# A change to a kernel

A Trainium2 kernel in raw Bass. Each change is traced through the code before it is run; then its result is given, and at the end why.

## The inputs

From the reference program:

~~~python
kernel_name = 'mk_adaln_ffn_d1_seqx_r8_3f3190'
~~~

The reference program's inputs, by name, type and shape:

~~~text
x: float32 [8, 256, 128]
cond_8: float32 [8, 8]
L0_cond_skill_gate: float32 [8, 128, 512]
L0_cond_skill_up: float32 [8, 128, 512]
L0_cond_skill_down: float32 [8, 512, 128]
L0_cond_shared_gate: float32 [128, 512]
L0_cond_shared_up: float32 [128, 512]
L0_cond_shared_down: float32 [512, 128]
L0_ffn_shared_w1: float32 [256, 128]
L0_ffn_shared_w2: float32 [128, 256]
L0_ffn_expert_w1: float32 [8, 256, 128]
L0_ffn_expert_w2: float32 [8, 128, 256]
L0_ffn_router_w: float32 [8, 128]
L0_ffn_ln_gamma: float32 [128]
L0_ffn_ln_beta: float32 [128]
~~~

## The kernel

This version passes the check below. Parts that the changes do not touch are left out, as marked.

~~~python
from contextlib import ExitStack
import concourse.bass as bass
from concourse import mybir
P = 128
ALU = mybir.AluOpType
ACT = mybir.ActivationFunctionType
F32 = mybir.dt.float32
F16 = mybir.dt.float16
U32 = mybir.dt.uint32
AX = mybir.AxisListType.X
WS = 256.0
LN_EPS = 1e-5
MIN_SCALE = 1e-5
def span(start, size):
    return slice(start, start + size) if isinstance(start, int) else bass.ds(start, size)
def moe_adaln_ffn(nc, x, cond, g_w, u_w, d_w, sg_w, su_w, sd_w, fs1, fs2, fe1, fe2, router, gamma, beta, out):
    B, S, D = x.shape
    E, _, I = g_w.shape
    NE, F, _ = fe1.shape
    assert (B, S, D, E, I, NE, F) == (8, 256, P, 8, 512, 8, 256)
    T = B * S
    BT = 2 * S
    NB = T // BT
    NT = BT // P
    NJ = S // P
    W = 3 * I
    SH = E
    NF = NE + 1
    FC = F // P
    K2 = 2
    F2_DVE = 8
    DOWN_LAG = 3
    SHQ = 2 * B
    NQ = SHQ + 4 * B
    PARTS = [(0, NT), (NT, NT), (2 * NT, NT), (3 * NT, NJ), (3 * NT + NJ, NJ)]
    TT = NB * NT
    X_PIECES = [(0, NJ), (NJ, NJ), (NT, NT), (2 * NT, NT), (3 * NT, NT)]
    X_BY_STEP = {0: 1, 2: 2, 4: 3, 8: 4, 12: 5}
    X_BESIDE = {0: 1, 2: 2, 5: 3, 9: 4}
    SPLIT_PARTS = [[] for _ in range(3)] + [[(k // 3, k % 3) for k in (2 * s, 2 * s + 1)] for s in range(12)] + [[]]
    STATISTICS_AT = [(1, 3), (2, 2), (3, 2)]
    NORM_AT = [(1, 6), (2, 4), (3, 4)]
    FEATURES_AT = [(2, 0), (2, 5), (3, 6)]
    LOGITS_AT = [(2, 1), (2, 6), (3, 7)]
    NG = 2
    G0 = [0, 2 * NT]
    GN = [2 * NT, NT + NJ]
    GP = [2, 4]
    GT = [n + NE - 1 for n in GN]
    DN = TT - NJ
    RUNS = [[3, 3, 2], [3, 3]]
    PIECES = [(0, 0, 3), (0, 3, 6), (0, 6, 8), (1, 8, 10), (1, 10, 12), (1, 12, 13), (1, 13, 14)]
    TILE_UNITS = [(0, 0, 4), (0, 4, 4), (0, 8, 4), (0, 12, 3), (1, 0, 4), (1, 4, 3), (1, 7, 3), (1, 10, 3)]
    assert all(sum(n for g, _, n in TILE_UNITS if g == h) == GT[h] for h in range(NG))
    UNITS = ([("shared", n) for n in range(3)] + [("tiles", j) for j in range(4)] + [("shared", 3)]
             + [("tiles", j) for j in range(4, 8)] + [("dense", d) for d in range(NE // 2)])
    TU = [UNITS.index(("tiles", j)) for j in range(len(TILE_UNITS))]
    LAST_SHARED = UNITS.index(("shared", NB - 1))
    SPLITS = [u for u, (kind, _) in enumerate(UNITS) if kind != "dense"]
    RING = [u for u in SPLITS if u != LAST_SHARED]
    sorted_dram = [nc.dram_tensor(f"sorted_scratch{g}", (GT[g] * P, D), F32, kind="Internal").ap() for g in range(NG)]
    routed_dram = [nc.dram_tensor(f"routed_scratch{g}", (GT[g] * P, D), F32, kind="Internal").ap() for g in range(NG)]
    with ExitStack() as ctx:
        def sb(name, shape, dt=F32):
            return ctx.enter_context(nc.sbuf_tensor(name, shape, dt))
        def sem(name):
            return ctx.enter_context(nc.semaphore(name))
        def group_units(g):
            return [j for j, (h, _, _) in enumerate(TILE_UNITS) if h == g]
# ... lines 70 to 72 left out
        earlier = sb("earlier", [P, P], F16)
# ... lines 74 to 91 left out
        SH_SLOT = 4
        SLOTS = [3, 1, 0, 2, SH_SLOT, 3, 1, 0]
# ... lines 94 to 97 left out
        at = NF * F + NF * F // 2
# ... lines 99 to 129 left out
        shared = sb("shared", [P, T])
# ... lines 131 to 138 left out
        h_all = sb("h_all", [P, T])
# ... lines 140 to 165 left out
        hsT = [sb(f"hsT{r}", [P, BT]) for r in range(2)]
        routed = sb("routed", [P, TT, D])
        def bank(name):
            return ctx.enter_context(nc.psum_tensor(name, [P, 512], F32))
# ... lines 170 to 176 left out
        ps_y = [ps_gate[1], ps_up[1]]
        ps_hT = ps_out
# ... lines 179 to 239 left out
        w2_done = sem("w2_done")
        hs_in = [sem(f"hs_in{j}") for j in range(len(TILE_UNITS))]
        ht_done = sem("ht_done")
        ht_taken = sem("ht_taken")
        hx_hi = sem("hx_hi")
        hx_done = sem("hx_done")
        z_done = sem("z_done")
        silu_done = sem("silu_done")
        y_done = sem("y_done")
        y_taken = sem("y_taken")
        dense_step = sem("dense_step")
        gates_done = sem("gates_done")
        y_stored = [sem(f"y_stored{g}") for g in range(NG)]
        gate_tanh = sem("gate_tanh")
        gstep = sem("gstep")
        prob_done = sem("prob_done")
        out_ready = sem("out_ready")
        out_stored = sem("out_stored")
        block = ctx.enter_context(nc.Block())
        def w_cols(e, part, col):
            return span(e * (2 * W) + (part * W + col), P)
        def raw_cols(slot, part):
            return region[:, span(slot * W + part * I, I)]
        def raw_down(slot):
            return raw_cols(slot, 2).rearrange("p (c d) -> p c d", d=D)
        def w_hi(e, col, size):
            return span(e * (2 * W) + col, size)
        def w_lo(e, col, size):
            return span(e * (2 * W) + (W + col), size)
        def spread(ap, n):
            return ap.unsqueeze(2).broadcast_to([P, ap.shape[1], n])
        def over_rows(ap, n):
            return ap.unsqueeze(1).broadcast_to([P, n, ap.shape[1]])
        def part_cols(part):
            first, tiles = PARTS[part]
            return [(first + t, slice((first + t) % NT * P, ((first + t) % NT + 1) * P)) for t in range(tiles)]
        def c_tile(t):
            return c_sb[:, t % (2 * NT) * P:(t % (2 * NT) + 1) * P]
        def unit_rows(j):
            _, first, tiles = TILE_UNITS[j]
            return slice(first * P, (first + tiles) * P)
        def hx_of(u):
            return hx_last if u == LAST_SHARED or UNITS[u][0] == "dense" else hx16[RING.index(u) % 2]
        def split_no(u):
            return SPLITS.index(u if UNITS[u][0] != "dense" else LAST_SHARED)
        @block.sync
        def _(sp):
            def load_x(n):
                first, tiles = X_PIECES[n]
                b, nb = first // NJ, tiles // NJ
                sp.dma_start(x_tok[:, first * P:(first + tiles) * P].rearrange("p (b r) -> p b r", b=nb),
                             x[b:b + nb].rearrange("b (p j) d -> p b (j d)", j=NJ)).then_inc(x_in[n], 16)
            def load_expert(e):
                slot, done = SLOTS[e], expert_in[e % 2]
                if e >= 2:
                    sp.wait_ge(done, 48 * (e // 2))
                users = [at for at in range(e) if SLOTS[at] == slot]
                if users:
                    sp.wait_ge(wlo_done, users[-1] + 1)
                if slot == SH_SLOT:
                    sp.wait_ge(shared_split, 2)
                sp.dma_start(raw_cols(slot, 0), g_w[e]).then_inc(done, 16)
                sp.dma_start(raw_cols(slot, 1), u_w[e]).then_inc(done, 16)
                sp.dma_start(raw_down(slot), d_w[e].rearrange("(c p) d -> p c d", p=P)).then_inc(done, 16)
# ... lines 304 to 336 left out
            def load_sorted(j):
                g, _, n = TILE_UNITS[j]
                for r, n_run in enumerate(RUNS[g]):
                    sp.wait_ge(scattered[g][r], 16 * n_run)
                sp.dma_start(hs_sb[j][:, 0:n, :],
                             sorted_dram[g][unit_rows(j)].rearrange("(i p) d -> p i d", p=P)).then_inc(hs_in[j], 16)
            def store_routed(j):
                g, _, n = TILE_UNITS[j]
                sp.wait_ge(y_taken, TU[j] + 1)
                sp.dma_start(routed_dram[g][unit_rows(j)].rearrange("(i p) d -> p i d", p=P),
                             y_sb[j][:, 0:n, :]).then_inc(y_stored[g], 16)
# ... lines 348 to 350 left out
            for j in group_units(1):
                load_sorted(j)
            for j in range(len(TILE_UNITS)):
                store_routed(j)
            def store(first, n, ready, count):
                sp.wait_ge(ready, count)
                sp.dma_start(out[first:first + n].rearrange("b (p j) d -> p b (j d)", j=NJ),
                             x_tok[:, first * S:(first + n) * S].rearrange("p (b r) -> p b r", b=n)
                             ).then_inc(out_stored, 16)
            store(0, 3, out_ready, 2)
            store(3, 1, out_ready, 3)
            store(4, 1, out_ready, 4)
            store(B - 1, 1, y_taken, len(UNITS))
            store(5, 1, out_ready, 5)
            store(6, 1, out_ready, 7)
            sp.wait_ge(out_stored, 16 * 6)
        @block.tensor
        def _(pe):
            def gate_up(Q, e):
                half, batch = Q % 2, Q // 2 if Q < SHQ else (Q - SHQ) // 4
                xs = slice(batch * S, (batch + 1) * S)
                for bank_, base, used, done in ((ps_gate[half], 0, gelu_done, gate_done),
                                                (ps_up[half], I, prod_done, gu_done)):
                    if Q >= 2:
# ... lines 375 to 377 left out
                    for m in range(2):
                        col = base + (2 * half + m) * P
                        dst = bank_[:, m * S:(m + 1) * S]
                        pe.matmul(dst, w16[:, w_cols(e, 0, col)], x16[:, 0, xs], start=True, stop=False)
                        pe.matmul(dst, w16[:, w_cols(e, 0, col)], x16[:, 1, xs], start=False, stop=False)
                        last = pe.matmul(dst, w16[:, w_cols(e, 1, col)], x16[:, 0, xs], start=False, stop=True)
                    last.then_inc(done, 1)
            def down_shared(Q):
# ... lines 386 to 397 left out
                last.then_inc(down_done, 1)
            def down(Q, e):
                batch, first, final = (Q - SHQ) // 4, Q % 4 == 0, Q % 4 == 3
                if first:
                    if batch < 2:
                        pe.wait_ge(shared_taken, B + batch - 1)
                    else:
                        pe.wait_ge(out_taken, batch - 1)
                pe.wait_ge(alo_done, Q - SHQ + 1)
                for t in range(NJ):
                    dst = ps_out[batch % 2][:, t * P:(t + 1) * P]
                    for m in range(2):
                        col = 2 * I + (2 * (Q % 2) + m) * P
                        hi, lo = (a16[:, Q % 4, part, m * S + t * P:m * S + (t + 1) * P] for part in range(2))
                        pe.matmul(dst, hi, w16[:, w_cols(e, 0, col)], start=first and t == m == 0, stop=False)
                        pe.matmul(dst, hi, w16[:, w_cols(e, 1, col)], start=False, stop=False)
                        last = pe.matmul(dst, lo, w16[:, w_cols(e, 0, col)], start=False, stop=final and t == m == 1)
                last.then_inc(down_done, 1)
            def x_transpose(n):
                pe.wait_ge(x_in[n], 16)
                if n >= 2:
                    pe.wait_ge(xlo_done, n - 1)
                first, tiles = X_PIECES[n]
                for t in range(tiles):
                    last = pe.transpose(x_bank[n][:, t * P:(t + 1) * P],
                                        x_tok[:, (first + t) * P:(first + t + 1) * P], ident[:, :])
                last.then_inc(xt_done, 1)
            def to_features(part, bank_free, count):
                pe.wait_ge(norm_done, part + 1)
                pe.wait_ge(bank_free, count)
                for t, cols in part_cols(part):
                    last = pe.transpose(ps_b[:, cols], norm[:, t, :], ident[:, :])
                last.then_inc(t2_done, 1)
            def logits(part):
                at = PARTS[part][0] % NT * P
                pe.wait_ge(h_done, part + 1)
                for i, (t, _) in enumerate(part_cols(part)):
                    last = pe.matmul(ps_b[:, at + i * NE:at + (i + 1) * NE], h_all[:, t * P:(t + 1) * P],
                                     routerT[:, :], start=True, stop=True)
                last.then_inc(logits_done, 1)
            def second_weights(k, bank_, bank_free, count):
                pe.wait_ge(bank_free, count)
                for f in range(2 * k, min(2 * k + 2, NF)):
                    if f < F2_DVE:
                        pe.wait_ge(wq_dve, f + 1)
                    else:
                        pe.wait_ge(wq_pool, f - F2_DVE + 1)
                    for c in range(FC):
                        last = pe.transpose(bank_[:, (f % 2) * F + c * P:(f % 2) * F + (c + 1) * P],
                                            f2_raw[:, f * F + c * P:f * F + (c + 1) * P], ident[:, :])
                last.then_inc(w2t_done, 1)
            def ranks(g):
                pe.wait_ge(chosen_done, GP[g])
                wide = (GN[g] + 1) * NE
                picks = chosen_e[g][:, :, :].rearrange("p t e -> p (t e)")
                pe.matmul(ps_b[:, 0:wide], earlier[:, :], picks, start=True, stop=False)
                for s in range(1, GN[g] + 1):
                    last = pe.matmul(ps_b[:, s * NE:wide], ones[:, :], picks[:, 0:wide - s * NE], start=False,
                                     stop=s == GN[g])
                last.then_inc(rank_done, 1)
            def chosen(m):
                at = (m // 2) * 8 + m % 2
                return pe.value_load(top_i[0:1, at:at + 1], min_val=0, max_val=E - 1)
            def warm_up(n):
                for _ in range(n):
                    pe.matmul(ps_out[1][:, 0:2 * P], zeros16[:, 0:P], zeros16[:, :], start=True, stop=True)
# ... lines 464 to 482 left out
            for Q in range(SHQ, NQ):
# ... lines 484 to 506 left out
                else:
                    down(Q - DOWN_LAG, experts[Q - DOWN_LAG])
            def sorted_T(j):
                n = TILE_UNITS[j][2]
                pe.wait_ge(hs_in[j], 16)
                if j >= 2:
                    pe.wait_ge(ht_taken, j - 1)
                else:
                    pe.wait_ge(out_taken, B - 1 + j)
                for t in range(n):
                    last = pe.transpose(ps_hT[j % 2][:, t * P:(t + 1) * P], hs_sb[j][:, t, :], ident[:, :])
                last.then_inc(ht_done, 1)
            tile_experts = {}
            def experts_of(g):
                pe.wait_ge(tiles_ready, g + 1)
                _, tile_experts[g] = nc.values_load_multi_w_load_instructions(
                    tile_e[g][0:1, :], engines=[mybir.EngineType.PE], min_val=1, max_val=NE, bass_reorder=False,
                    skip_runtime_bounds_check_because="tile_tables takes the minimum of a count and NE - 1, and adds 1")
            def tile_expert(j, t):
                g, first, _ = TILE_UNITS[j]
                return tile_experts[g][first + t]
            def first_layer(u):
                kind, at = UNITS[u]
                hx = hx_of(u)
                pe.wait_ge(hx_done, split_no(u) + 1)
                if kind == "shared":
                    pe.wait_ge(tern_in[0], 16 * FC)
                else:
                    pe.wait_ge(tern_in[1], 16 * FC * NE)
                for k in range(2):
                    if u == 0:
                        pe.wait_ge((gelu_done, prod_done)[k], NQ - 1)
                    else:
                        pe.wait_ge(silu_done, 2 * u + k - 1)
                    if kind == "shared":
                        for part in range(2):
                            last = pe.matmul(ps_z[k][:, :], tern1T[:, k * P:(k + 1) * P], hx[:, part, :],
                                             start=part == 0, stop=part == 1)
                    elif kind == "dense":
                        f = 2 * at + k + 1
                        for c in range(FC):
                            for part in range(2):
                                last = pe.matmul(ps_z[k][:, c * S:(c + 1) * S],
                                                 tern1T[:, f * F + c * P:f * F + (c + 1) * P], hx[:, part, S:2 * S],
                                                 start=part == 0, stop=part == 1)
                    else:
                        for t in range(2 * k, min(2 * k + 2, TILE_UNITS[at][2])):
                            for c in range(FC):
                                w = tern1T[:, bass.ds(tile_expert(at, t) * F + c * P, P)]
                                col = (t % 2) * F + c * P
                                for part in range(2):
                                    last = pe.matmul(ps_z[k][:, col:col + P], w, hx[:, part, t * P:(t + 1) * P],
                                                     start=part == 0, stop=part == 1)
                    last.then_inc(z_done, 1)
            def second_layer(u):
                kind, at = UNITS[u]
                pe.wait_ge(w2_done, 1 if kind == "shared" else 5)
                if u < 2:
                    pe.wait_ge((gelu_done, prod_done)[u], NQ)
                else:
                    pe.wait_ge(y_taken, u - 1)
                pe.wait_ge(silu_done, 2 * u + 2)
                for t in range(TILE_UNITS[at][2] if kind == "tiles" else NT):
                    for c in range(FC):
                        if kind == "shared":
                            s = s_sb[(2 * u + c) % 4][:, t * P:(t + 1) * P]
                            w = w2q[:, c * P:(c + 1) * P]
                        elif kind == "dense":
                            s = s_sb[(2 * u + t // NJ) % 4][:, c * S + t % NJ * P:c * S + (t % NJ + 1) * P]
                            f = 2 * at + t // NJ + 1
                            w = w2q[:, f * F + c * P:f * F + (c + 1) * P]
                        else:
                            col = (t % 2) * F + c * P
                            s = s_sb[(2 * u + t // 2) % 4][:, col:col + P]
                            w = w2q[:, bass.ds(tile_expert(at, t) * F + c * P, P)]
                        last = pe.matmul(ps_y[u % 2][:, t * P:(t + 1) * P], s, w, start=c == 0, stop=c == FC - 1)
                last.then_inc(y_done, 1)
            first_layer(0)
            down(NQ - 3, experts[NQ - 3])
            down(NQ - 2, experts[NQ - 2])
            first_layer(1)
            down(NQ - 1, experts[NQ - 1])
            to_features(3, ldif_done, 3)
            sorted_T(0)
            second_layer(0)
            logits(3)
            first_layer(2)
            sorted_T(1)
            ranks(1)
            second_layer(1)
            experts_of(0)
            for u in range(TU[0], len(UNITS)):
                if u == LAST_SHARED:
                    sorted_T(4)
                if u == TU[7] + 1:
                    second_layer(u - 1)
                first_layer(u)
                if u == LAST_SHARED:
                    experts_of(1)
                    sorted_T(5)
                elif u + 2 in TU[2:4] + TU[6:]:
                    sorted_T(TU.index(u + 2))
                if u == TU[1]:
                    to_features(4, slots_ready, 2)
                if u == TU[2]:
                    logits(4)
                if u != TU[7] + 1:
# ... lines 614 to 616 left out
        def _(act):
# ... lines 618 to 623 left out
            def shared_hi(part):
                act.wait_ge(shared_in[part], 16)
                act.activation(w16[:, w_hi(SH, part * I, I)], raw_cols(SH_SLOT, part), ACT.Copy,
                               scale=WS).then_inc(whi_done, 1)
            def x_hi(n):
                act.wait_ge(xt_done, n + 1)
                first, tiles = X_PIECES[n]
                act.activation(x16[:, 0, first * P:(first + tiles) * P], x_bank[n][:, 0:tiles * P],
                               ACT.Copy).then_inc(xhi_done, 1)
            def expert_hi(e, part):
                act.wait_ge(expert_in[e % 2], 48 * (e // 2 + 1))
                act.activation(w16[:, w_hi(e, part * I, I)], raw_cols(SLOTS[e], part), ACT.Copy,
                               scale=WS).then_inc(whi_done, 1)
            def gelu(Q):
                act.wait_ge(gate_done, Q + 1)
                if Q >= 2:
                    act.wait_ge(prod_done, Q - 1)
                act.activation(g_sb[:, Q % 2, :], ps_gate[Q % 2][:, :], ACT.Gelu_apprx_tanh,
                               scale=1.0 / WS).then_inc(gelu_done, 1)
            def act_part_hi(Q):
                act.wait_ge(prod_done, Q + 1)
                act.wait_ge(down_done, Q - 3)
                act.activation(a16[:, Q % 4, 0, :], a_sb[:, Q % 2, :], ACT.Copy).then_inc(ahi_done, 1)
# ... lines 647 to 649 left out
            def take_shared(b):
                act.wait_ge(down_done, 2 * b + 2)
                act.activation(shared[:, b * S:(b + 1) * S], ps_out[b % 2][:, 0:S], ACT.Copy,
                               scale=1.0 / WS).then_inc(shared_taken, 1)
# ... lines 654 to 665 left out
            def abs_sums(f):
                if f >= 1:
                    act.wait_ge(abs_done, f)
                for c in range(FC):
                    act.activation(abs_junk[:, c * P:(c + 1) * P], f1_raw[:, (f * FC + c) * P:(f * FC + c + 1) * P],
                                   ACT.Abs, scale=1.0 / D, accum_out=sums[:, 3 * f + c:3 * f + c + 1])
                act.activation(abs_junk[:, F:2 * F], f2_raw[:, f * F:(f + 1) * F], ACT.Abs, scale=1.0 / F,
                               accum_out=sums[:, 3 * f + FC:3 * f + FC + 1]).then_inc(abs_done, 1)
            def second_weights(k, bank_):
                cols = slice(2 * k * F, min(2 * k + 2, NF) * F)
                act.wait_ge(w2t_done, k + 1)
                act.activation(w2q[:, cols], bank_[:, 0:cols.stop - cols.start], ACT.Copy).then_inc(w2_done, 1)
            def normalise(part):
                act.wait_ge(rstd_done, part + 1)
                for t, _ in part_cols(part):
                    last = act.activation(norm[:, t, :], c_tile(t), ACT.Identity,
                                          bias=shift[:, t % NT:t % NT + 1], scale=rstd[:, t % NT:t % NT + 1])
                last.then_inc(norm_done, 1)
            def features(part):
                first, tiles = PARTS[part]
                act.wait_ge(t2_done, part + 1)
                act.activation(h_all[:, first * P:(first + tiles) * P],
                               ps_b[:, first % NT * P:(first % NT + tiles) * P], ACT.Identity, bias=beta_sb[:, :],
                               scale=gamma_sb[:, :]).then_inc(h_done, 1)
# ... lines 690 to 694 left out
            for Q in range(SHQ, NQ):
# ... lines 696 to 719 left out
                if (i, q) in FEATURES_AT:
                    features(FEATURES_AT.index((i, q)))
            def sorted_features(j):
                n = TILE_UNITS[j][2] * P
                act.wait_ge(ht_done, j + 1)
                if j >= 2:
                    act.wait_ge(hx_done, split_no(TU[j - 2]) + 1)
                act.activation(hsT[j % 2][:, 0:n], ps_hT[j % 2][:, 0:n], ACT.Identity, bias=beta_sb[:, :],
                               scale=gamma_sb[:, :]).then_inc(ht_taken, 1)
            def silu(u):
                kind, at = UNITS[u]
                if u >= 2:
                    act.wait_ge(y_done, u - 1)
                if kind == "tiles":
                    g, first, n = TILE_UNITS[at]
                    act.wait_ge(tile_scales, g + 1)
                for k in range(2):
                    dst = s_sb[(2 * u + k) % 4]
                    act.wait_ge(z_done, 2 * u + k + 1)
                    if kind == "shared":
                        last = act.activation(dst[:, :], ps_z[k][:, :], ACT.Silu, scale=scales[:, k:k + 1])
                    elif kind == "dense":
                        for c in range(FC):
                            f = 2 * at + k + 1
                            last = act.activation(dst[:, c * S:(c + 1) * S], ps_z[k][:, c * S:(c + 1) * S], ACT.Silu,
                                                  scale=scales[:, 3 * f + c:3 * f + c + 1])
                    else:
                        for t in range(2 * k, min(2 * k + 2, n)):
                            for c in range(FC):
                                col = (t % 2) * F + c * P
                                last = act.activation(dst[:, col:col + P], ps_z[k][:, col:col + P], ACT.Silu,
                                                      scale=tile_scale[g][:, c, first + t:first + t + 1])
                    last.then_inc(silu_done, 1)
            act.activation(abs_junk[:, 0:NT], neg_half[:, :], ACT.Silu)
            act.wait_ge(thr_done, NF)
            silu(0)
            act_part_hi(NQ - 1)
            normalise(3)
            features(3)
            sorted_features(0)
            silu(1)
            normalise(4)
            silu(2)
            sorted_features(1)
            for u in range(TU[0], len(UNITS)):
                silu(u)
                if u == TU[1]:
                    features(4)
                if u == TU[5]:
                    act.wait_ge(ldif_done, len(PARTS))
                    act.activation(lth[:, :, :], ldif[:, :, :], ACT.Tanh, scale=0.5).then_inc(gate_tanh, 1)
                if u + 2 in TU[2:]:
                    sorted_features(TU.index(u + 2))
        @block.vector
        def _(dve):
            def weight_lo(e, slot, part):
                return dve.scalar_tensor_tensor(out=w16[:, w_lo(e, part * I, I)], in0=raw_cols(slot, part),
                                                scalar=WS, in1=w16[:, w_hi(e, part * I, I)],
                                                op0=ALU.mult, op1=ALU.subtract)
            def x_lo(n):
                dve.wait_ge(xhi_done, n + 1)
                first, tiles = X_PIECES[n]
                cols = slice(first * P, (first + tiles) * P)
                dve.tensor_tensor(x16[:, 1, cols], x_bank[n][:, 0:tiles * P], x16[:, 0, cols],
                                  ALU.subtract).then_inc(xlo_done, 1)
# ... lines 785 to 790 left out
            def choose_experts(b):
                dve.max(top_v[:, b, :], cond_sb[:, b, :]).then_inc(pick, 1)
                dve.wait_ge(pick, 2 * b + 1)
                dve.max_index(top_i[:, b * 8:(b + 1) * 8], top_v[:, b, :], cond_sb[:, b, :]).then_inc(pick, 1)
            def product(Q, weight):
                dst = a32[:, Q % 4, :] if Q < SHQ else a_sb[:, Q % 2, :]
                dve.wait_ge(gelu_done, Q + 1)
                dve.wait_ge(gu_done, Q + 1)
                if 4 <= Q < SHQ:
                    dve.wait_ge(down_done, Q - 3)
                if Q >= SHQ + 2:
                    dve.wait_ge(alo_done, Q - SHQ - 1)
                dve.scalar_tensor_tensor(out=dst, in0=g_sb[:, Q % 2, :], scalar=weight,
                                         in1=ps_up[Q % 2][:, :], op0=ALU.mult, op1=ALU.mult).then_inc(prod_done, 1)
            def act_part_lo(Q):
                dve.wait_ge(ahi_done, Q - SHQ + 1)
                dve.wait_ge(down_done, Q - 3)
                dve.tensor_tensor(a16[:, Q % 4, 1, :], a_sb[:, Q % 2, :], a16[:, Q % 4, 0, :],
                                  ALU.subtract).then_inc(alo_done, 1)
# ... lines 810 to 832 left out
            def take_batch(b):
                n = b // 2
                dve.wait_ge(down_done, SHQ + 4 * b + 4)
                if n >= 2:
                    dve.wait_ge(norm_done, n - 1)
                dve.scalar_tensor_tensor(out=c_sb[:, b % 4 * S:(b % 4 + 1) * S], in0=ps_out[b % 2][:, 0:S],
                                         scalar=1.0 / (WS * WS), in1=shared[:, b * S:(b + 1) * S],
                                         op0=ALU.mult, op1=ALU.add).then_inc(out_taken, 1)
            def statistics(part):
                first, tiles = PARTS[part]
                cols = slice(first % NT, first % NT + tiles)
                dve.wait_ge(out_taken, (first + tiles) // NJ)
                for t, _ in part_cols(part):
                    last = dve.bn_stats(stats[:, t % NT, :], c_tile(t))
                last.then_inc(stats_done, 1)
                dve.wait_ge(stats_done, 2 * part + 1)
                for t, _ in part_cols(part):
                    last = dve.bn_aggr(mean_var[:, t % NT, :], stats[:, t % NT, :])
                last.then_inc(stats_done, 1)
                dve.wait_ge(stats_done, 2 * part + 2)
                if part >= 1:
                    dve.wait_ge(rstd_done, min(part, 3))
                dve.tensor_scalar(var_e[:, cols], mean_var[:, cols, 1], LN_EPS, None, ALU.add)
                dve.tensor_scalar(neg_mean[:, cols], mean_var[:, cols, 0], -1.0, None, ALU.mult).then_inc(var_done, 1)
            def choose(part):
                first, n = PARTS[part]
                at = first % NT * P
                lg = ps_b[:, at:at + n * NE].rearrange("p (t e) -> p t e", e=NE)
                mine = ldif[:, first:first + n, :]
                if first >= DN:
                    picks = dense_e[:, :, :]
                else:
                    g = int(first >= G0[1])
                    picks = chosen_e[g][:, first - G0[g]:first - G0[g] + n, :]
                dve.wait_ge(logits_done, part + 1)
                dve.tensor_reduce(lmax[:, 0:n], lg, AX, ALU.max).then_inc(lmax_done, 1)
                dve.wait_ge(lmax_done, part + 1)
                dve.tensor_tensor(mine, lg, spread(lmax[:, 0:n], NE), ALU.subtract).then_inc(ldif_done, 1)
                dve.wait_ge(ldif_done, part + 1)
                dve.scalar_tensor_tensor(out=score[:, 0:n, :], in0=mine, scalar=0.0, in1=rank_desc[:, 0:n, :],
                                         op0=ALU.is_ge, op1=ALU.mult).then_inc(score_done, 1)
                dve.wait_ge(score_done, part + 1)
                dve.tensor_reduce(smax[:, 0:n], score[:, 0:n, :], AX, ALU.max).then_inc(smax_done, 1)
                dve.wait_ge(smax_done, part + 1)
                dve.tensor_tensor(picks, score[:, 0:n, :], spread(smax[:, 0:n], NE),
                                  ALU.is_equal).then_inc(chosen_done, 1)
            SS = 10
            def sort(g):
                n = GN[g]
                picks = chosen_e[g][:, 0:n, :]
                rank = ps_b[:, 0:n * NE].rearrange("p (t e) -> p t e", e=NE)
                count = ps_b[:, n * NE:(n + 1) * NE]
                dve.wait_ge(sort_const, 1)
                dve.wait_ge(rank_done, g + 1)
                dve.tensor_tensor(over[:, :, 0:n], spread(count, n), tile_start[:, :, 0:n],
                                  ALU.is_gt).then_inc(sstep, 1)
                dve.wait_ge(sstep, SS * g + 1)
                dve.tensor_reduce(n_tiles[:, :], over[:, :, 0:n], AX, ALU.add).then_inc(sstep, 1)
                dve.wait_ge(sstep, SS * g + 2)
                dve.tensor_tensor(n_below[:, :, :], over_rows(n_tiles[:, :], NE), below_e[:, :, :],
                                  ALU.mult).then_inc(sstep, 1)
                dve.wait_ge(sstep, SS * g + 3)
                dve.tensor_reduce(first_tile[:, :], n_below[:, :, :], AX, ALU.add).then_inc(sstep, 1)
                dve.wait_ge(sstep, SS * g + 4)
                dve.tensor_tensor(end_tile[:, :], first_tile[:, :], n_tiles[:, :], ALU.add)
                dve.scalar_tensor_tensor(out=place[:, 0:n, :], in0=over_rows(first_tile[:, :], n), scalar=float(P),
                                         in1=rank, op0=ALU.mult, op1=ALU.add).then_inc(sstep, 1)
                dve.wait_ge(sstep, SS * g + 5)
                dve.tensor_tensor(place[:, 0:n, :], place[:, 0:n, :], picks, ALU.mult).then_inc(sstep, 1)
                dve.wait_ge(sstep, SS * g + 6)
                dve.tensor_reduce(slot_f[:, 0:n], place[:, 0:n, :], AX, ALU.add).then_inc(sstep, 1)
                dve.wait_ge(sstep, SS * g + 7)
                dve.tensor_scalar(slot_u[g][:, :], slot_f[:, 0:n], 0.0, None, ALU.add).then_inc(slots_ready, 1)
            def tile_tables(g):
                tiles = GT[g]
# ... lines 908 to 917 left out
                dve.wait_ge(thr_done, NF)
                for c in range(FC):
                    last = dve.tensor_tensor(tile_sc[:, c, 0:tiles, :], tile_is[:, 0:tiles, :],
                                             over_rows(of_expert[:, :, c], tiles), ALU.mult)
                last.then_inc(sstep, 1)
                dve.wait_ge(sstep, SS * g + 10)
                for c in range(FC):
                    last = dve.tensor_reduce(tile_scale[g][:, c, :], tile_sc[:, c, 0:tiles, :], AX, ALU.add)
                last.then_inc(tile_scales, 1)
            def split(u):
                kind, at = UNITS[u]
                dst, no = hx_of(u), split_no(u)
                if kind == "shared":
                    n, src = BT, h_all[:, at * BT:(at + 1) * BT]
                    dve.wait_ge(h_done, len(PARTS) if u == LAST_SHARED else at + 1)
                else:
                    n = TILE_UNITS[at][2] * P
                    src = hsT[at % 2][:, 0:n]
                    dve.wait_ge(ht_taken, at + 1)
                if u in RING and RING.index(u) >= 2:
                    dve.wait_ge(z_done, 2 * RING[RING.index(u) - 2] + 2)
                dve.tensor_copy(dst[:, 0, 0:n], src).then_inc(hx_hi, 1)
                dve.wait_ge(hx_hi, no + 1)
                dve.tensor_tensor(dst[:, 1, 0:n], src, dst[:, 0, 0:n], ALU.subtract).then_inc(hx_done, 1)
            def add_shared(u):
                n = UNITS[u][1]
                mine = x_tok[:, n * BT:(n + 1) * BT]
                dve.wait_ge(y_done, u + 1)
                dve.tensor_tensor(mine, ps_y[u % 2][:, :], mine, ALU.add).then_inc(y_taken, 1)
            def take_routed(u):
                j = UNITS[u][1]
                n = TILE_UNITS[j][2]
                dve.wait_ge(y_done, u + 1)
                dve.tensor_copy(y_sb[j][:, 0:n, :].rearrange("p i d -> p (i d)"),
                                ps_y[u % 2][:, 0:n * P]).then_inc(y_taken, 1)
            def add_dense(u):
                d = UNITS[u][1]
                dve.wait_ge(gates_done, 1)
                dve.wait_ge(y_done, u + 1)
                dve.wait_ge(y_taken, u)
                for k in range(2):
                    for t in range(NJ):
                        mine = x_tok[:, (DN + t) * P:(DN + t + 1) * P]
                        y = ps_y[u % 2][:, (k * NJ + t) * P:(k * NJ + t + 1) * P]
                        last = dve.scalar_tensor_tensor(out=mine, in0=y, scalar=gate[:, t, 2 * d + k:2 * d + k + 1],
                                                        in1=mine, op0=ALU.mult, op1=ALU.add)
                    if k == 0:
                        last.then_inc(dense_step, 1)
                        dve.wait_ge(dense_step, d + 1)
                last.then_inc(y_taken, 1)
            def round_second(f):
                two = slice(3 * f + FC, 3 * f + 3)
                f2 = f2_raw[:, f * F:(f + 1) * F]
                dve.wait_ge(thr_done, f + 1)
                for sign, (dst, op) in enumerate(((above2, ALU.is_gt), (below2, ALU.is_lt))):
                    last = dve.tensor_scalar(dst[:, :], f2, halves[:, sign, two], scales[:, two], op, ALU.mult)
                last.then_inc(second_dve, 1)
                dve.wait_ge(second_dve, f + 1)
                dve.tensor_tensor(f2, above2[:, :], below2[:, :], ALU.subtract).then_inc(wq_dve, 1)
                dve.wait_ge(wq_dve, f + 1)
            seconds = [(0, 3), (0, 5), (0, 7), (1, 1), (1, 4), (1, 7), (2, 3), (2, 5)]
            dve.wait_ge(pick, 2 * B + 2)
            for Q in range(SHQ, NQ):
# ... lines 981 to 987 left out
                if (i, q) == (3, 5):
                    split(1)
                if (i, q) in STATISTICS_AT:
                    statistics(STATISTICS_AT.index((i, q)))
                if (i, q) in LOGITS_AT[:2]:
                    choose(LOGITS_AT.index((i, q)))
                if (i, q) == (3, 4):
                    tile_tables(0)
                if (i, q) == (2, 4):
                    split(0)
                if (i, q) == (3, 0):
                    sort(0)
                if q == 6:
                    take_batch(2 * i)
                if (i, q) == (3, 6):
                    statistics(3)
                if (i, q) in seconds:
                    round_second(seconds.index((i, q)))
            def take(u):
                kind, _ = UNITS[u]
                if kind == "tiles":
                    take_routed(u)
                elif kind == "shared":
                    add_shared(u)
                else:
                    add_dense(u)
            act_part_lo(NQ - 1)
            choose(2)
            split(2)
            take_batch(B - 1)
            statistics(4)
            split(TU[0])
            choose(3)
            take(0)
            sort(1)
            split(TU[1])
            take(1)
            take(2)
            def routing():
                dve.wait_ge(gate_tanh, 1)
                dve.tensor_scalar(lden[:, :, :], lth[:, :, :], -1.0, 1.0, ALU.mult, ALU.add).then_inc(gstep, 1)
                dve.wait_ge(gstep, 1)
                dve.reciprocal(lden[:, :, :], lden[:, :, :]).then_inc(gstep, 1)
                dve.wait_ge(gstep, 2)
# ... lines 1032 to 1037 left out
                dve.wait_ge(prob_done, 1)
                dve.wait_ge(chosen_done, len(PARTS))
                dve.tensor_tensor(gate[:, :, :], dense_e[:, :, :], spread(prob[:, DN:TT], NE),
                                  ALU.mult).then_inc(gates_done, 1)
            def finish(k):
                _, first, last_tile = PIECES[k]
                dve.wait_ge(gathered[k], 16 * (last_tile - first))
                for t in range(first, last_tile):
                    mine = x_tok[:, t * P:(t + 1) * P]
                    last = dve.scalar_tensor_tensor(out=mine, in0=routed[:, t, :], scalar=prob[:, t:t + 1], in1=mine,
                                                    op0=ALU.mult, op1=ALU.add)
                last.then_inc(out_ready, 1)
            for u in range(TU[0], len(UNITS)):
                kind, at = UNITS[u]
                if u + 2 in SPLITS:
                    split(u + 2)
                if u == TU[1]:
                    tile_tables(1)
                if u == TU[4]:
                    choose(4)
                if u == TU[6]:
                    routing()
                take(u)
                if kind == "dense" and at == 0:
                    finish(0)
                    finish(1)
                elif kind == "dense" and at < 3:
                    finish(at + 1)
            for k in range(4, len(PIECES)):
                finish(k)
        @block.gpsimd
        def _(pool):
            pool.memset(zeros[:, :], 0.0).then_inc(zeros_done, 1)
            pool.memset(ident[:, :], 0.0).then_inc(const_step, 1)
            pool.wait_ge(const_step, 1)
            pool.affine_select(out=ident[:, :], in_=ident[:, :], compare_op=ALU.not_equal, fill=1.0, base=0,
                               pattern=[[-1, P]], channel_multiplier=1).then_inc(const_step, 1)
            pool.wait_ge(const_step, 2)
# ... lines 1076 to 1097 left out
            def round_first(f):
                all3 = slice(3 * f, 3 * f + 3)
                pool.wait_ge(abs_done, f + 1)
                pool.tensor_scalar(scales[:, all3], sums[:, all3], MIN_SCALE, None, ALU.max).then_inc(tstep, 1)
                pool.wait_ge(tstep, 2 * f + 1)
                for sign in range(2):
# ... lines 1104 to 1116 left out
            def round_second(f):
                two = slice(3 * f + FC, 3 * f + 3)
                f2 = f2_raw[:, f * F:(f + 1) * F]
                for sign, (dst, op) in enumerate(((above2p, ALU.is_gt), (below2p, ALU.is_lt))):
                    last = pool.tensor_scalar(dst[:, :], f2, halves[:, sign, two], scales[:, two], op, ALU.mult)
                last.then_inc(second_pool, 1)
                pool.wait_ge(second_pool, f - F2_DVE + 1)
                pool.tensor_tensor(f2, above2p[:, :], below2p[:, :], ALU.subtract).then_inc(wq_pool, 1)
                pool.wait_ge(wq_pool, f - F2_DVE + 1)
            def deviation(part):
                first, tiles = PARTS[part]
                cols = slice(first % NT, first % NT + tiles)
                pool.wait_ge(var_done, part + 1)
                if part >= 1:
                    pool.wait_ge(norm_done, min(part, 3))
                pool.tensor_tensor(rstd[:, cols], var_e[:, cols], neg_half[:, cols], ALU.pow).then_inc(pow_done, 1)
                pool.wait_ge(pow_done, part + 1)
                pool.tensor_tensor(shift[:, cols], neg_mean[:, cols], rstd[:, cols], ALU.mult).then_inc(rstd_done, 1)
            def scatter(g, r):
                for t in range(sum(RUNS[g][:r]), sum(RUNS[g][:r + 1])):
                    pool.indirect_dma_start(out=sorted_dram[g],
                                            out_offset=bass.IndirectOffsetOnAxis(ap=slot_u[g][:, t:t + 1], axis=0),
                                            in_=norm[:, G0[g] + t, :], in_offset=None).then_inc(scattered[g][r], 16)
            def gather(k):
                g, first, last_tile = PIECES[k]
                pool.wait_ge(y_stored[g], 16 * len(group_units(g)))
                for t in range(first, last_tile):
                    at = t - G0[g]
                    pool.indirect_dma_start(out=routed[:, t, :], out_offset=None, in_=routed_dram[g],
                                            in_offset=bass.IndirectOffsetOnAxis(ap=slot_u[g][:, at:at + 1], axis=0)
                                            ).then_inc(gathered[k], 16)
# ... lines 1148 to 1170 left out
_INS = ["x", "cond_8", "L0_cond_skill_gate", "L0_cond_skill_up", "L0_cond_skill_down", "L0_cond_shared_gate",
        "L0_cond_shared_up", "L0_cond_shared_down", "L0_ffn_shared_w1", "L0_ffn_shared_w2", "L0_ffn_expert_w1",
        "L0_ffn_expert_w2", "L0_ffn_router_w", "L0_ffn_ln_gamma", "L0_ffn_ln_beta"]
def kernel(**inputs):
# ... lines 1175 to 1179 left out
    for name in _INS:
        a = np.ascontiguousarray(inputs[name])
        arrays[f"in_{name}"] = a
        args.append(nc.dram_tensor(f"in_{name}", a.shape, mybir.dt.from_np(a.dtype), kind="ExternalInput").ap())
    out = nc.dram_tensor("out", arrays["in_x"].shape, F32, kind="ExternalOutput").ap()
# ... lines 1185 to 1188 left out
~~~

## The check

Each version is built for the chip and then run in the instruction-level simulator with its race detector on. The run must end, and the outputs must be finite and agree with the reference within bounds. A version can fail by a data race, a semaphore race, a deadlock, NaN or inf, wrong values, a read of memory that it has not written, or a refusal by the build. The simulator fills memory that was never written with NaN and refuses most reads of bytes that still belong to an earlier tile.

## Change 1, to the kernel above

~~~diff
--- before.py
+++ after.py
@@ -246,6 +246,7 @@
         z_done = sem("z_done")
         silu_done = sem("silu_done")
         y_done = sem("y_done")
+        y_half = sem("y_half")
         y_taken = sem("y_taken")
         dense_step = sem("dense_step")
         gates_done = sem("gates_done")
@@ -360,8 +361,8 @@
             store(0, 3, out_ready, 2)
             store(3, 1, out_ready, 3)
             store(4, 1, out_ready, 4)
+            store(5, 1, out_ready, 5)
             store(B - 1, 1, y_taken, len(UNITS))
-            store(5, 1, out_ready, 5)
             store(6, 1, out_ready, 7)
             sp.wait_ge(out_stored, 16 * 6)
         @block.tensor
@@ -558,15 +559,18 @@
                                     last = pe.matmul(ps_z[k][:, col:col + P], w, hx[:, part, t * P:(t + 1) * P],
                                                      start=part == 0, stop=part == 1)
                     last.then_inc(z_done, 1)
-            def second_layer(u):
+            def second_layer(u, tiles=None):
                 kind, at = UNITS[u]
+                n = TILE_UNITS[at][2] if kind == "tiles" else NT
                 pe.wait_ge(w2_done, 1 if kind == "shared" else 5)
                 if u < 2:
                     pe.wait_ge((gelu_done, prod_done)[u], NQ)
                 else:
                     pe.wait_ge(y_taken, u - 1)
                 pe.wait_ge(silu_done, 2 * u + 2)
-                for t in range(TILE_UNITS[at][2] if kind == "tiles" else NT):
+                if kind == "dense":
+                    pe.wait_ge(ht_taken, len(TILE_UNITS))
+                for t in tiles or range(n):
                     for c in range(FC):
                         if kind == "shared":
                             s = s_sb[(2 * u + c) % 4][:, t * P:(t + 1) * P]
@@ -579,20 +583,24 @@
                             col = (t % 2) * F + c * P
                             s = s_sb[(2 * u + t // 2) % 4][:, col:col + P]
                             w = w2q[:, bass.ds(tile_expert(at, t) * F + c * P, P)]
-                        last = pe.matmul(ps_y[u % 2][:, t * P:(t + 1) * P], s, w, start=c == 0, stop=c == FC - 1)
-                last.then_inc(y_done, 1)
+                        bank_ = ps_hT[u % 2] if kind == "dense" and t >= NJ else ps_y[u % 2]
+                        last = pe.matmul(bank_[:, t * P:(t + 1) * P], s, w, start=c == 0, stop=c == FC - 1)
+                    if kind == "dense" and t == NJ - 1:
+                        last.then_inc(y_half, 1)
+                    if t == n - 1:
+                        last.then_inc(y_done, 1)
             first_layer(0)
-            down(NQ - 3, experts[NQ - 3])
-            down(NQ - 2, experts[NQ - 2])
+            for Q in range(NQ - 3, NQ):
+                down(Q, experts[Q])
+            sorted_T(0)
             first_layer(1)
-            down(NQ - 1, experts[NQ - 1])
+            second_layer(0, range(NJ))
             to_features(3, ldif_done, 3)
-            sorted_T(0)
-            second_layer(0)
+            second_layer(0, range(NJ, NT))
             logits(3)
-            first_layer(2)
             sorted_T(1)
             ranks(1)
+            first_layer(2)
             second_layer(1)
             experts_of(0)
             for u in range(TU[0], len(UNITS)):
@@ -750,13 +758,13 @@
                                 last = act.activation(dst[:, col:col + P], ps_z[k][:, col:col + P], ACT.Silu,
                                                       scale=tile_scale[g][:, c, first + t:first + t + 1])
                     last.then_inc(silu_done, 1)
+            act_part_hi(NQ - 1)
             act.activation(abs_junk[:, 0:NT], neg_half[:, :], ACT.Silu)
             act.wait_ge(thr_done, NF)
             silu(0)
-            act_part_hi(NQ - 1)
+            sorted_features(0)
             normalise(3)
             features(3)
-            sorted_features(0)
             silu(1)
             normalise(4)
             silu(2)
@@ -924,21 +932,30 @@
                 for c in range(FC):
                     last = dve.tensor_reduce(tile_scale[g][:, c, :], tile_sc[:, c, 0:tiles, :], AX, ALU.add)
                 last.then_inc(tile_scales, 1)
-            def split(u):
+            def split_source(u):
                 kind, at = UNITS[u]
-                dst, no = hx_of(u), split_no(u)
                 if kind == "shared":
-                    n, src = BT, h_all[:, at * BT:(at + 1) * BT]
+                    return BT, h_all[:, at * BT:(at + 1) * BT]
+                n = TILE_UNITS[at][2] * P
+                return n, hsT[at % 2][:, 0:n]
+            def split_high(u):
+                kind, at = UNITS[u]
+                n, src = split_source(u)
+                if kind == "shared":
                     dve.wait_ge(h_done, len(PARTS) if u == LAST_SHARED else at + 1)
                 else:
-                    n = TILE_UNITS[at][2] * P
-                    src = hsT[at % 2][:, 0:n]
                     dve.wait_ge(ht_taken, at + 1)
                 if u in RING and RING.index(u) >= 2:
                     dve.wait_ge(z_done, 2 * RING[RING.index(u) - 2] + 2)
-                dve.tensor_copy(dst[:, 0, 0:n], src).then_inc(hx_hi, 1)
-                dve.wait_ge(hx_hi, no + 1)
+                dve.tensor_copy(hx_of(u)[:, 0, 0:n], src).then_inc(hx_hi, 1)
+            def split_low(u):
+                n, src = split_source(u)
+                dst = hx_of(u)
+                dve.wait_ge(hx_hi, split_no(u) + 1)
                 dve.tensor_tensor(dst[:, 1, 0:n], src, dst[:, 0, 0:n], ALU.subtract).then_inc(hx_done, 1)
+            def split(u):
+                split_high(u)
+                split_low(u)
             def add_shared(u):
                 n = UNITS[u][1]
                 mine = x_tok[:, n * BT:(n + 1) * BT]
@@ -953,12 +970,15 @@
             def add_dense(u):
                 d = UNITS[u][1]
                 dve.wait_ge(gates_done, 1)
-                dve.wait_ge(y_done, u + 1)
                 dve.wait_ge(y_taken, u)
                 for k in range(2):
+                    if k == 0:
+                        dve.wait_ge(y_half, d + 1)
+                    else:
+                        dve.wait_ge(y_done, u + 1)
                     for t in range(NJ):
                         mine = x_tok[:, (DN + t) * P:(DN + t + 1) * P]
-                        y = ps_y[u % 2][:, (k * NJ + t) * P:(k * NJ + t + 1) * P]
+                        y = (ps_y, ps_hT)[k][u % 2][:, (k * NJ + t) * P:(k * NJ + t + 1) * P]
                         last = dve.scalar_tensor_tensor(out=mine, in0=y, scalar=gate[:, t, 2 * d + k:2 * d + k + 1],
                                                         in1=mine, op0=ALU.mult, op1=ALU.add)
                     if k == 0:
@@ -999,8 +1019,6 @@
                     sort(0)
                 if q == 6:
                     take_batch(2 * i)
-                if (i, q) == (3, 6):
-                    statistics(3)
                 if (i, q) in seconds:
                     round_second(seconds.index((i, q)))
             def take(u):
@@ -1012,14 +1030,16 @@
                 else:
                     add_dense(u)
             act_part_lo(NQ - 1)
+            statistics(3)
             choose(2)
             split(2)
             take_batch(B - 1)
             statistics(4)
-            split(TU[0])
             choose(3)
+            split_high(TU[0])
+            sort(1)
+            split_low(TU[0])
             take(0)
-            sort(1)
             split(TU[1])
             take(1)
             take(2)
@@ -1061,9 +1081,12 @@
                 if kind == "dense" and at == 0:
                     finish(0)
                     finish(1)
-                elif kind == "dense" and at < 3:
-                    finish(at + 1)
-            for k in range(4, len(PIECES)):
+                if kind == "dense" and at == 1:
+                    finish(2)
+                    finish(3)
+                if kind == "dense" and at == 2:
+                    finish(4)
+            for k in range(5, len(PIECES)):
                 finish(k)
         @block.gpsimd
         def _(pool):
~~~

### Trace

1. Diff in order.
 - New semaphore `y_half`.
 - SP: `store(5, 1, out_ready, 5)` moves ahead of `store(B - 1, ...)`.
 - PE `second_layer`: gains `tiles`; dense tiles t>=2 go to `ps_hT[u % 2]` (= `ps_out`), with a `ht_taken` wait; increments depend on t.
 - PE order: `down(47)` before `first_layer(1)`, `sorted_T(0)` earlier, `second_layer(0)` in halves, `first_layer(2)` after `ranks(1)`.
 - ACT: `act_part_hi(47)` first, `sorted_features(0)` before `normalise(3)`.
 - DVE: `split` cut into high and low; `add_dense` reads two banks; `statistics(3)` leaves the loop; `sort(1)` goes between the halves of `split(TU[0])`; `finish` calls shift.

2. Constants: NT=4, NJ=2, NQ=48, SHQ=16, TU=[3,4,5,6,8,9,10,11], LAST_SHARED=7, dense units 12..15. RING is [0,1,2,3,4,5,6,8,9,10,11].

3. Stores: does `out_ready` 5 cover batch 5? Batch 5 is tiles 10 and 11, which is piece 4. `finish(0..4)` run in order, so the fifth increment is `finish(4)`, issued after unit 14. It does not depend on any store. `store(7)` then waits `y_taken` 16, and `store(6)` waits 7. There are still six stores against `16 * 6`. Consistent.

4. `second_layer(0)` in halves. The first call has `range(0,2)`; t never equals n-1=3, so no `y_done`. The second call, `range(2,4)`, increments once at t=3. `y_done` therefore still counts one per unit. Within the bank `ps_y[0]`, each t has c=0 with start and c=1 with stop, finished before the next start, so a cleared bit harms no open group. The default `tiles=None` gives `range(n)`. For a tiles unit with n=3, the increment is at t=2. Right.

5. Dense banks: who used `ps_hT[0]` before unit 12? Its last user is `sorted_T(6)`, read by `sorted_features(6)`; for bank 1 it is j=7. `pe.wait_ge(ht_taken, len(TILE_UNITS))` needs 8, so both reads have completed. The batch reads by `take_batch` ended at `out_taken` 8, which `sorted_T(1)` awaited. Unit 14 reuses bank 0 after `y_taken` 13, which `add_dense(12)` posts on its final read. Unit 15 waits for 14 likewise. Can the eighth `ht_taken` be late forever? The PE issues `sorted_T(7)` at u=9 and ACT `sorted_features(7)` at u=9, both before the dense units. No cycle.

6. Does the DVE collide with the PE? After `y_half` d+1 the DVE reads `ps_y[u%2]` columns 0..255 while the PE writes `ps_hT[u%2]` columns 256..511, a different bank. The Trainium skill's PSUM page makes a collision a matter of bank and quadrant, so separate banks are clean. For k=1 the DVE waits `y_done` u+1, and its columns (2+t)*128 match the PE's t*P for t=2,3. Its two tensor inputs are one PSUM and one SBUF, which is legal. `y_half` is raised by one in-order engine, once per dense unit: values 1..4 against d+1. The matmul carries the increment itself, and the tensor engine page has matmuls completing in program order, so t=0 is covered too.

7. The x_tok chain in `add_dense`: it still waits `y_taken` u first, and `dense_step` d+1 sits between k=0 and k=1. The read-modify-write order holds.

8. PE/ACT tail: can it deadlock? PE: `first_layer(0)` needs `hx_done` 1 and gelu/prod 47. `down(47)` needs `alo_done` 32, from `act_part_lo(47)`, which needs `ahi_done` 32. ACT now issues `act_part_hi(47)` first, waiting `prod_done` 48 and `down_done` 44, which `down(43)` posts in the Q loop. Then `silu(0)` waits `z_done` 1 and 2. `sorted_T(0)` waits `hs_in[0]` and `out_taken` 7, which is batch 6 leaving `ps_out[0]`; batch 7 lies in `ps_out[1]`, so there is no overlap with `down(47)`. `sorted_features(0)` waits `ht_done` 1.

9. ACT is now held at `sorted_features(0)` before `normalise(3)`. Would the scatter of group 0 need `normalise(3)`? Group 0 is tiles 0..7, parts 0 and 1. Pool's order is left out; if it puts `deviation(3)` or even `deviation(4)` ahead of the scatter, these wait `var_done` 4 or 5 and `norm_done` 3. The DVE reaches `statistics(4)` after `take_batch(7)`, fed by `down(47)`, which precedes `sorted_T(0)`. No cycle in either order.

10. `statistics(3)` moved past the loop. It waits `out_taken` 7 (taken at (3,6)) and `rstd_done` 3, both available. It reads c_tile 12 and 13, c_sb slots 4 and 5; `take_batch(7)` writes slots 6 and 7. Could a loop wait depend on `var_done` 4? `normalise(3)` lies in the tail. Pool's `round_second(8)` feeding the PE's loop is in unseen lines; `tile_tables(0)` at (3,4) already awaits `thr_done` 9, so at least `round_first` does not sit behind it. The rest cannot be judged.

11. Continue the PE: `first_layer(1)` waits `hx_done` 2, from `split(1)`, and `silu_done` 1, 2, both from `silu(0)`. Half of `second_layer(0)` waits `silu_done` 2. `to_features(3)` waits `norm_done` 4 and `ldif_done` 3; `choose(2)` precedes on the DVE. `logits(3)` waits `h_done` 4. `sorted_T(1)` waits `out_taken` 8. `ranks(1)` waits `chosen_done` 4 from `choose(3)`. None needs `sort(1)` or `take(0)`.

12. DVE at that time: `split(2)` waits `z_done` 2; `choose(3)` waits `logits_done` 4; `split_high(3)` waits `ht_taken` 1 and, with RING index 3, `z_done` 2*1+2=4, from `first_layer(1)`, already issued before `logits(3)`. `sort(1)` waits `rank_done` 2, which needs only step 11. Then `split_low(3)` waits `hx_hi` 4 and posts `hx_done` 4. Between the halves `hsT[0]` is stable, since `sorted_features(2)` waits `hx_done` 4. The hi half of `hx16[1]` has no other writer there.

13. `first_layer(2)` late: it waits `hx_done` 3 and `silu_done` 3, 4 from `silu(1)`, whose `z_done` 4 is satisfied. `silu(2)` waits `y_done` 1 and `z_done` 6, then `sorted_features(1)`; the PE does not wait on `ht_taken` until `sorted_T(2)`. `ps_b` after `ranks(1)`: the next writer is `to_features(4, slots_ready, 2)`, after `sort(1)` has read it. `sstep` enters `sort(1)` at 10 as before.

14. `finish(3)` and `finish(4)` earlier: their gathers need `y_stored[1]` 64, that is `y_taken` 12, before any dense unit. x_tok tiles 8..11 are disjoint from dense tiles 14 and 15. The increment order stays 1..7.

15. Weighing: every traced wait has an earlier source and no bank has two unordered users. The riskiest new access is the dense write into `ps_hT`, closed by `pe.wait_ge(ht_taken, len(TILE_UNITS))` and, on reuse, `pe.wait_ge(y_taken, u - 1)`. The residual doubt is Pool's unseen order around `deviation(3)`, which could only give a hang. The forecast is a pass.

Verdict before the run: it passes the check (chance of passing: 88 in 100).

### Result

The version passed the check. It also gave the right result on a Trainium2 chip.

## Why change 1 passed

A near version failed with a data race:

~~~text
PsumBankConflict: PSUM bank conflict (core 0): DVE READ(ps_gate1) and the earlier PE WRITE(ps_gate1) both use PSUM bank 1, partitions 0-31, and nothing orders them: the earlier instruction is PE instruction #1393 and engine DVE is only synchronized with PE instructions through #1389.
Prior Instruction I-5083 :  PE Matmult out=[dt.float32@ps_gate1_set+384:[[512, 128], [1, 128]]] in=[dt.float32@region_set+640:[[7680, 128], [1, 128]], dt.float32@region_set+5376:[[7680, 128], [1, 128]]] start_tensor_calc=False stop_tensor_calc=True tile_size=(128, 128) tile_position=(0, 0)  update:S[y_done]++1
[cut]
~~~

From that version to this one:

~~~diff
--- before.py
+++ after.py
@@ -569,4 +569,6 @@
                     pe.wait_ge(y_taken, u - 1)
                 pe.wait_ge(silu_done, 2 * u + 2)
+                if kind == "dense":
+                    pe.wait_ge(ht_taken, len(TILE_UNITS))
                 for t in tiles or range(n):
                     for c in range(FC):
@@ -582,5 +584,6 @@
                             s = s_sb[(2 * u + t // 2) % 4][:, col:col + P]
                             w = w2q[:, bass.ds(tile_expert(at, t) * F + c * P, P)]
-                        last = pe.matmul(ps_y[u % 2][:, t * P:(t + 1) * P], s, w, start=c == 0, stop=c == FC - 1)
+                        bank_ = ps_hT[u % 2] if kind == "dense" and t >= NJ else ps_y[u % 2]
+                        last = pe.matmul(bank_[:, t * P:(t + 1) * P], s, w, start=c == 0, stop=c == FC - 1)
                     if kind == "dense" and t == NJ - 1:
                         last.then_inc(y_half, 1)
@@ -976,5 +979,5 @@
                     for t in range(NJ):
                         mine = x_tok[:, (DN + t) * P:(DN + t + 1) * P]
-                        y = ps_y[u % 2][:, (k * NJ + t) * P:(k * NJ + t + 1) * P]
+                        y = (ps_y, ps_hT)[k][u % 2][:, (k * NJ + t) * P:(k * NJ + t + 1) * P]
                         last = dve.scalar_tensor_tensor(out=mine, in0=y, scalar=gate[:, t, 2 * d + k:2 * d + k + 1],
                                                         in1=mine, op0=ALU.mult, op1=ALU.add)
~~~

The easiest place to break is `add_dense` with k=0. It now starts at `y_half` d+1, while the PE still has four dense matmuls to run: t=2 and t=3, c=0 and c=1.

The line that keeps it right is `bank_ = ps_hT[u % 2] if kind == "dense" and t >= NJ else ps_y[u % 2]`, mirrored by `(ps_y, ps_hT)[k][u % 2]` in the DVE.

The near version wrote those tiles into `ps_y[u % 2]`. Its message names PE #1393, output offset +384 (t=3), update `y_done`, against a DVE read of `ps_gate1` synchronized only through #1389. The four matmuls between fit `y_half` being the last one known; likely the read is the k=0 half. Disjoint columns did not help. The rule is a skill page's and the message's: two engines on one PSUM bank and quadrant must be ordered, whatever the addresses.

The second bank had been used for `sorted_T`. `pe.wait_ge(ht_taken, len(TILE_UNITS))` puts all eight ACT reads before the first dense write. On reuse, `pe.wait_ge(y_taken, u - 1)` gives 13 for unit 14 and 14 for unit 15, posted after both DVE halves. Removing the `ht_taken` wait alone was not run.

The trace in hindsight. The forecast was right. Step 6 decided it, with step 5 clearing the earlier users of `ps_hT`. Recounted: `ht_taken` 8, `y_half` 1 to 4, `y_taken` 13 and 14 on reuse, `down_done` 44, `z_done` 4 before `split_high(TU[0])`, `y_stored[1]` 64. Steps 9 and 10 left Pool's order around `deviation(3)` open, because those lines are left out; the pass settles that no hang arises there in the simulator, and the chip run also ended with the right result. Step 13's `sstep` count leans on `tile_tables`, which is partly left out.

To carry over. When a consumer is released after the first half of a producer's PSUM output, check that the second half goes to another bank, since disjoint columns of one bank still collide, and that the borrowed bank's earlier readers are awaited.
